# A change to a kernel

A Trainium2 kernel in Tile. Each change is traced through the code before it is run; then its result is given, and at the end why.

## The inputs

The reference program's inputs, by name, type and shape:

~~~text
L0_attn_x: float32 [8, 512, 256]
L0_attn_qkv_w: float32 [768, 256]
L0_attn_qkv_b: float32 [768]
L0_attn_w1w: float32 [64, 256]
L0_attn_w2w: float32 [64, 256]
L0_attn_r1w: float32 [64, 256]
L0_attn_r2w: float32 [64, 256]
L0_attn_memv_w: float32 [256, 256]
L0_attn_memv_b: float32 [256]
L0_attn_memg_w: float32 [16, 256]
L0_attn_memg_b: float32 [16]
L0_attn_mem_scale: float32 [16]
L0_attn_iter_mix: float32 []
L0_attn_out_w: float32 [256, 256]
L0_attn_out_b: float32 [256]
L0_attn_decay_logits: float32 [16]
L0_ffn_w1: float32 [4, 256, 1024]
L0_ffn_b1: float32 [4, 1024]
L0_ffn_w2: float32 [4, 1024, 256]
L0_ffn_b2: float32 [4, 256]
L0_ffn_wr: float32 [256, 4]
L0_ffn_br: float32 [4]
~~~

## The kernel

This version passes the check below. Parts that the changes do not touch are left out, as marked.

~~~python
from contextlib import ExitStack
import concourse.bass as bass
import concourse.tile as tile
from concourse import mybir
from concourse._compat import with_exitstack
from concourse.bass_types import dram_disjoint_views
from concourse.masks import make_identity
F32 = mybir.dt.float32
F32R = mybir.dt.float32r
BF16 = mybir.dt.bfloat16
I32 = mybir.dt.int32
AF = mybir.ActivationFunctionType
ALU = mybir.AluOpType
AX = mybir.AxisListType
PSUM = bass.MemoryType.PSUM
DRAM = bass.MemoryType.DRAM
P = 128
B, T, D, H, DH = 8, 512, 256, 16, 16
NC = T // P
KD = D // P
E, HID = 4, 1024
KH = HID // P
NL = 6
# ... lines 24 to 28 left out
NST = 4
ROW = 3 * DH
MAXROW = P - 2
VW = 32
GT = 256
ZONE = B * T + GT
# ... lines 35 to 41 stand in the diff
R_G, R_S, R_R, R_A, R_N = 0, 16, 32, 36, 37
L_W1, L_R1, L_W2, L_R2, L_G, L_U, L_N = 0, 96, 192, 288, 384, 400, 496
def f32(ap):
    return ap.bitcast(F32)
@with_exitstack
def tile_plucker_attention_moe(
    ctx: ExitStack,
    tc: tile.TileContext,
    x: bass.AP,
    wqk: bass.AP,
    wv: bass.AP,
    wm: bass.AP,
    wl: bass.AP,
    wo: bass.AP,
    qkb: bass.AP,
# ... lines 57 to 68 left out
):
    nc = tc.nc
    ET = mybir.EngineType
    keep = ctx.enter_context(tc.tile_pool(name="keep", bufs=1))
# ... lines 73 to 76 left out
    dram = ctx.enter_context(tc.tile_pool(name="dram", bufs=1, space=DRAM))
    lists = nc.dram_tensor("lists", (IDLE + GT, RW), F32, kind="Internal").ap()
    ways = dram_disjoint_views(lists, 2 * B * NC + E + 1)
    acc = nc.dram_tensor("acc", (B * T + GT, D), F32, kind="Internal").ap()
    bgd = dram.tile([E, P, 2, KH], F32, name="bgd")
# ... lines 82 to 86 left out
    with ExitStack() as sa:
        cons = sa.enter_context(tc.tile_pool(name="cons", bufs=1))
        sp_ = ExitStack()
        early = sp_.enter_context(tc.tile_pool(name="early", bufs=1, side="right"))
        px = sa.enter_context(tc.tile_pool(name="px", bufs=4))
        q1 = sa.enter_context(tc.tile_pool(name="q1", bufs=1))
        q2 = sa.enter_context(tc.tile_pool(name="q2", bufs=2))
# ... lines 94 to 101 left out
        ps_s = sa.enter_context(tc.tile_pool(name="ps_s", bufs=2, space=PSUM))
        ps_t = sa.enter_context(tc.tile_pool(name="ps_t", bufs=2, space=PSUM))
        ps_o = sa.enter_context(tc.tile_pool(name="ps_o", bufs=1, space=PSUM))
        def mm(name):
            return ps_mm.tile([P, 512], F32, tag="mm", name=name)
        xs = {}
        su = ExitStack()
        p1 = p2 = su.enter_context(tc.tile_pool(name="su", bufs=2, side="right"))
        def load_x(b):
            xs[b] = px.tile([P, NC, RW], F32, tag="x", name=f"x{b}")
            nc.sync.dma_start(
                out=xs[b][:, :, :D], in_=x[b * T : (b + 1) * T, :].rearrange("(c p) d -> p c d", p=P)
            )
        def by_rows(src):
            return src.rearrange("(k p) m -> p k m", p=P)
        def split_weight(src, n, name, eng, st=None, pool=early):
# ... lines 118 to 139 left out
        wps = mm("wps")
# ... lines 141 to 149 left out
        wo_s = split_weight(None, D, "wo", nc.vector, wof, cons)
        wr_sb = cons.tile([P, KD, E], F32, name="wr_sb")
        nc.sync.dma_start(out=wr_sb, in_=wr.rearrange("(k p) m -> p k m", p=P))
        b1g = keep.tile([P, E, 2, KH], F32, name="b1g")
        nc.sync.dma_start(out=b1g[:, :, 0, :], in_=b1.rearrange("p (e k) -> p e k", e=E))
# ... lines 155 to 160 stand in the diff
        causal = cons.tile([P, T], BF16, name="causal")
        nc.gpsimd.memset(causal, 0.0)
        nc.gpsimd.affine_select(
            out=causal[:, T - P :],
            in_=causal[:, T - P :],
            compare_op=ALU.is_ge,
            fill=-BIG,
            base=0,
            pattern=[[-1, P]],
            channel_multiplier=1,
# ... lines 171 to 179 stand in the diff
            base=0,
# ... lines 181 to 188 stand in the diff
        nc.gpsimd.memset(lower, 0.0)
        for e in range(1, E):
            nc.gpsimd.memset(lower[:, e, 0:e], 1.0)
        at_ = (tops, tops, mid, mid)
# ... lines 193 to 197 left out
        vps = [at_[2 * i].tile([P, NC, H, VW], F32, name=f"vp{i}") for i in range(2)]
# ... lines 199 to 201 left out
        mbr = early.tile([2, D], F32R, name="mbr")
        mbs = p1.tile([1, 2, D], F32R, name="mbs")
# ... lines 204 to 236 left out
        base = cons.tile([H, 2], F32, name="base")
# ... lines 238 to 244 left out
        for i in range(2):
# ... lines 246 to 259 left out
            for c in range(NC):
                at = (i * NC + c) * H
# ... lines 262 to 265 left out
        def three(ps, lhs, rhs, more=False):
# ... lines 267 to 276 left out
        p1, p2 = q1, q2
        e1 = sp_.enter_context(tc.tile_pool(name="e1", bufs=1, side="right"))
        e2 = sp_.enter_context(tc.tile_pool(name="e2", bufs=2, side="right"))
        pm = sp_.enter_context(tc.tile_pool(name="pm", bufs=4, side="right"))
        mems, scrs, xsps, vals = {}, {}, {}, {}
        def stack(b, g):
            at = (4 * b + g) % NST
# ... lines 284 to 300 left out
        def chain(fs, n=1):
            def one(i):
                fs[i]()
                if i + 1 < len(fs):
                    later(lambda: one(i + 1), n)
            later(lambda: one(0), n)
        def project(b):
            xb = xs[b][:, :, :D]
            xsp = xsps[b] = e1.tile([P, 2, KD, T], F32R, tag="xsp", name=f"xsp{b}")
            for cc in range(NC // 2):
# ... lines 311 to 317 left out
                def post(cc=cc, tp=tp):
                    cols = slice(cc * 2 * P, (cc + 1) * 2 * P)
                    tpv = tp.rearrange("p (k t) -> p k t", k=KD)
                    nc.scalar.copy(xsp[:, 0, :, cols], tpv)
                    def rest():
                        nc.vector.tensor_tensor(
                            xsp[:, 1, :, cols], tpv, f32(xsp[:, 0, :, cols]), ALU.subtract
                        )
                    return rest
                yield post
            for half in range(2):
                for m in (half, 2 + half):
# ... lines 330 to 335 left out
                    def post(m=m, ps=ps):
                        sp = e2.tile([P, 2, T], F32R, tag="qksp", name=f"qksp{b}_{m}")
                        bias = qkb_sb[:, m : m + 1]
                        nc.scalar.activation(sp[:, 0, :], ps, AF.Identity, bias=bias)
                        nc.scalar.activation(f32(sp[:, 1, :]), ps, AF.Identity, bias=bias)
                        scr = scrs[b, m] = dr.tile(
                            [8, ROW, T], F32, tag=f"scr{m}", name=f"scr{b}_{m}"
                        )
                        def rest():
                            nc.gpsimd.tensor_tensor(
                                sp[:, 1, :], f32(sp[:, 1, :]), f32(sp[:, 0, :]), ALU.subtract
                            )
                            for i, a in enumerate((0, 0, 1) if m < 2 else (0, 1, 0)):
                                nc.sync.dma_start(
                                    out=scr[:, i * DH : (i + 1) * DH, :], in_=f32(sp[:, a, :])
                                )
                        return rest
                    yield post
        def lines(b):
            xsp = xsps[b]
            pl = e1.tile([P, NC, L_N], F32, tag="pl", name=f"pl{b}")
            for c in range(NC):
# ... lines 358 to 363 left out
                def post(c=c, ps=ps):
                    nc.scalar.copy(pl[:, c, L_R1:], ps[:, : L_N - L_R1])
                    if c < NC - 1:
                        return
                    nc.gpsimd.memset(pl[0:1, 0, L_W1:L_R1], 0.0)
                    nc.sync.dma_start(
                        out=pl[1:P, :, L_W1:L_R1], in_=pl[0 : P - 1, :, L_U:]
                    )
                    nc.sync.dma_start(
                        out=pl[0:1, 1:NC, L_W1:L_R1], in_=pl[P - 1 : P, 0 : NC - 1, L_U:]
                    )
                    arg = vals[b, "arg"] = e2.tile([P, 2, NC, H], F32, tag="arg", name=f"arg{b}")
                    later(
                        lambda: nc.vector.tensor_tensor(
                            arg[:, 1], pl[:, :, L_G:L_U],
                            rowb[:, R_G : R_G + H].unsqueeze(1).to_broadcast([P, NC, H]), ALU.add,
                        ),
                        2,
                    )
                vals[b, "pl"] = pl
                yield post
        def remember(b):
            pl = vals.pop((b, "pl"))
            a1 = pl[:, :, L_W1:L_W2].rearrange("p c (g n) -> p c g n", n=6)
            a2 = pl[:, :, L_W2:L_G].rearrange("p c (g n) -> p c g n", n=6)
            G = 2 * H
            t1 = e1.tile([P, NC, G, NL], F32, tag="t1", name=f"t1_{b}")
            t2 = e1.tile([P, NC, G, NL], F32, tag="t2", name=f"t2_{b}")
# ... lines 392 to 405 left out
            pool.tensor_tensor(
                t2[:, :, :, 3:6], a1[:, :, :, 3:6], a2[:, :, :, 2:5], ALU.mult
            )
            yield
            lw = e1.tile([P, NC, H, NL], F32, tag="lw", name=f"lw{b}")
            lr = e1.tile([P, NC, H, NL], F32, tag="lr", name=f"lr{b}")
            pool.tensor_tensor(lw, t1[:, :, :H, :], t2[:, :, :H, :], ALU.subtract)
            yield
            for lo, hi in ((0, 3), (3, 0)):
                pool.tensor_tensor(
                    lr[:, :, :, lo : lo + 3],
                    t1[:, :, H:, hi : hi + 3],
                    t2[:, :, H:, hi : hi + 3],
                    ALU.subtract,
# ... lines 420 to 431 stand in the diff
                    lambda: nc.vector.tensor_reduce(rn[:, 1, :], sqs[1], AX.X, ALU.add),
                    lambda: nc.vector.tensor_scalar(rn, rn, 1e-24, None, ALU.max),
                    lambda: nc.vector.reciprocal(rn, rn),
                ]
            )
            yield
            full = [P, NC, H, NL]
            sw = e1.tile([P, NC, H], F32, tag="sw", name=f"sw{b}")
# ... lines 440 to 500 stand in the diff
            each = [P, NC, H]
            sg = e1.tile(each, F32, tag="sg", name=f"sg{b}")
            gated = e2.tile([P, NC], F32, tag="gated", name=f"gated{b}")
            nc.vector.tensor_scalar(mix, lr, al[:, 1:2], None, ALU.mult)
            chain(
                [
                    lambda: nc.vector.scalar_tensor_tensor(
                        mix.rearrange(flat), rdm.rearrange(flat), al[:, 0:1], mix.rearrange(flat),
                        ALU.mult, ALU.add,
                    ),
                    lambda: pool.tensor_tensor(mix, mix, rdm, ALU.mult),
# ... lines 512 to 544 left out
        def values(b):
            xsp = xsps.pop(b)
            vp = vps[b % 2]
            for c in range(NC):
# ... lines 549 to 556 left out
                def post(c=c, ps=ps):
                    nc.scalar.copy(
                        vp[:, c, :, 0:DH], ps[:, :D].rearrange("p (h d) -> p h d", d=DH)
                    )
                    mems[b, c] = pm.tile([P, D], F32, tag="mem", name=f"mem{b}_{c}")
                    nc.scalar.copy(mems[b, c], ps[:, D:])
                    at = xs[b][:, c, :D]
                    nc.gpsimd.tensor_tensor(at, at, cvec, ALU.add)
                yield post
        lows = {}
        def scores(b, h):
            at, p, r = (4 * b + h // 4) % NST, h % 4 // 2, h % 2
# ... lines 569 to 590 left out
        def greatest(b, g):
            at = (4 * b + g) % NST
# ... lines 593 to 601 left out
            def post():
                lt = p2.tile([32, P], F32R, tag="lt", name=f"lt{b}_{g}")
                nc.scalar.copy(lt, tp[:32, :P])
                nc.sync.dma_start(
                    out=f32(qst[at][MAXROW:]).rearrange("s i j t -> s (i j t)"), in_=f32(lt)
                )
# ... lines 608 to 612 left out
        def weigh(b, g):
            at = (4 * b + g) % NST
            pts = {}
            def bank(i, heads):
# ... lines 617 to 635 left out
                if (i, heads) in ((0, (3,)), (1, (3,)), (2, (1, 3))):
                    for _, at0 in SHARE[i]:
                        diag = pts[i][:, :, at0 : at0 + P]
                        nc.gpsimd.affine_select(
                            out=diag, in_=diag, compare_op=ALU.is_ge, fill=0.0,
                            base=0, pattern=[[0, 4], [1, P]], channel_multiplier=-1,
# ... lines 642 to 644 left out
                    outs[b, g, "ps"] = ps_o.tile([P, T], F32, tag="o", name=f"o{b}_{g}")
# ... lines 646 to 664 left out
            def turn(c):
                tp = mm(f"otp{b}_{c}")
                for g in range(4):
                    nc.tensor.transpose(
                        tp[:, g * P : (g + 1) * P], outs[b, g][:, c * P : (c + 1) * P], ident
                    )
                def after():
                    tv = tp.rearrange("p (h w) -> p h w", w=VW)
                    rr = p2.tile([P, H, 1], F32, tag="rr", name=f"rr{b}_{c}")
                    nc.vector.reciprocal(rr, tv[:, :, DH : DH + 1])
                    so[c] = p2.tile([P, D], F32, tag="so", name=f"so{b}_{c}")
                    nc.vector.tensor_tensor(
                        so[c].rearrange("p (h d) -> p h d", h=H), tv[:, :, :DH],
                        rr.to_broadcast([P, H, DH]), ALU.mult,
                    )
                return after
# ... lines 681 to 714 left out
                        sq = p1.tile([P, D], BF16, tag="sq", name=f"sqy{b}_{i}")
# ... lines 716 to 747 left out
        def route(b):
            row = xs[b]
# ... lines 750 to 789 left out
            def choose():
# ... lines 791 to 796 left out
                nc.gpsimd.iota(
                    row[:, :, R_ID : R_ID + 1].bitcast(I32), pattern=[[P, NC], [0, 1]],
                    base=b * T, channel_multiplier=1,
# ... lines 800 to 824 left out
            def gates2():
                nc.vector.reciprocal(top, top)
                got = row[:, :, R_GATE : R_GATE + E]
# ... lines 828 to 843 left out
            at = p2.tile([P, 2, NC], I32, tag="at", name=f"at{b}")
            def places():
                place = p2.tile(few, F32, tag="place", name=f"place{b}")
# ... lines 847 to 852 left out
                for k in range(2):
# ... lines 854 to 857 left out
                    nc.vector.tensor_reduce(atf[:, k, :], mine, AX.X, ALU.add)
                nc.vector.tensor_copy(at, atf)
            yield places
            for c in range(NC):
                for k in range(2):
                    nc.gpsimd.indirect_dma_start(
                        out=ways[(b * NC + c) * 2 + k],
                        out_offset=bass.IndirectOffsetOnAxis(ap=at[:, k, c : c + 1], axis=0),
                        in_=row[:, c, :],
                        in_offset=None,
                    )
                    yield
        w2r, csum = [], []
        def expert_weights(pool, raws):
# ... lines 872 to 922 stand in the diff
            lo, hi = ((0, LEAD), (LEAD, G))[i]
            n = hi - lo
# ... lines 925 to 931 stand in the diff
            until = small([P, E + 1], "until")
            past = small([P, n, E], "past")
            ge = small([P, n], "ge")
            skip = small([P, E], "skip")
            row0 = small([P, n], "row0")
            reg = small([P, 2, n], "reg", I32)
            pick = small([P, n, E], "pick")
            tables[i] = (lo, reg, pick)
# ... lines 940 to 951 stand in the diff
                )
                v.tensor_reduce(groups, full, AX.X, ALU.add)
            def cut():
                if i == 1:
                    v.tensor_tensor(groups, groups, used[:, :E], ALU.subtract)
# ... lines 957 to 993 left out
        TG = GT // P
        view = "(c p) d -> p c d"
        def idle_rows():
            idle = late["idle"]
# ... lines 998 to 1000 left out
            for e in range(E):
# ... lines 1002 to 1005 left out
                nc.sync.dma_start(
                    out=ways[2 * B * NC + e][bass.ds(end, GT), :].rearrange(view, p=P), in_=idle
                )
        late = {}
        group = {}
        ended = []
        accs = dram_disjoint_views(acc, TG)
        fins = dram_disjoint_views(out, TG)
        def reg_of(g, i, engine, most):
            lo, reg, _ = tables[int(g >= LEAD)]
            return nc.values_load(
                reg[0:1, i, g - lo : g - lo + 1], engines=[engine], min_val=0, max_val=most
            )
        def fetch_rows(g):
            xg = late["xg"][g % 6]
# ... lines 1021 to 1043 stand in the diff
            xg = group[g]["xg"]
            prev = late["f2"].tile([P, TG, D], F32, tag="prev", name=f"prev{g}")
            for c in range(TG):
                nc.gpsimd.indirect_dma_start(
                    out=prev[:, c, :], out_offset=None,
                    in_=acc[: LEAD_B * T, :] if g < LEAD else acc[:, :], in_offset=ids(g, c),
                )
            lo, _, pick = tables[int(g >= LEAD)]
            mine = late["f2"].tile([P, TG, E], F32, tag="fmine", name=f"fmine{g}")
            nc.vector.tensor_tensor(
                mine, xg[:, :, R_GATE : R_GATE + E],
                pick[:, g - lo : g - lo + 1, :].to_broadcast([P, TG, E]), ALU.mult,
            )
            gate = late["f2"].tile([P, TG], F32, tag="gate", name=f"gate{g}")
            nc.vector.tensor_reduce(gate, mine, AX.X, ALU.add)
            group[g].update(prev=prev, gate=gate)
        def turn(g):
            xg = group[g]["xg"]
            tp = mm(f"xt{g}").rearrange("p (k t) -> p k t", k=KD)
            for k in range(KD):
                for i in range(TG):
                    nc.tensor.transpose(
                        tp[:, k, i * P : (i + 1) * P], xg[:, i, k * P : (k + 1) * P], ident
                    )
            xsp = late["f2"].tile([P, 2, KD, GT], F32R, tag="xgs", name=f"xgs{g}")
            nc.scalar.copy(xsp[:, 0], tp)
            nc.vector.tensor_tensor(xsp[:, 1], tp, f32(xsp[:, 0]), ALU.subtract)
# ... lines 1071 to 1083 stand in the diff
            gr["hf"][m] = hf = late["f3"].tile([P, GT], F32, tag="hf", name=f"hf{g}_{m}")
            nc.scalar.activation(hf, ps, AF.Gelu, bias=gr["bg"][:, 0, m : m + 1])
        def lead(g, m):
            gr = group[g]
            bg, hf = gr["bg"], gr["hf"].pop(m)
            gr["hs"][m] = hs = late["f6"].tile([P, 2, GT], F32R, tag="hs", name=f"hs{g}_{m}")
            nc.scalar.activation(hs[:, 0, :], hf, AF.Identity, bias=bg[:, 1, m : m + 1])
            nc.vector.scalar_tensor_tensor(
                hs[:, 1, :], hf, bg[:, 1, m : m + 1], f32(hs[:, 0, :]), ALU.add, ALU.subtract
            )
        def outputs(g, m):
# ... lines 1095 to 1104 stand in the diff
                    nc.tensor.matmul(
                        gr["ps"][:, c * D : (c + 1) * D], lhsT=hs[:, a, c * P : (c + 1) * P],
                        rhs=w2r[0][:, bass.ds(gr["e"], 1), w, m, :].rearrange("p e d -> p (e d)"),
                        start=(c == 0 and m == 0 and n == 0),
                        stop=(c == TG - 1 and m == KH - 1 and n == 2),
                    )
        def add(g):
            gr = group[g]
            gr["z"] = z = late["f2"].tile([P, TG, D], F32, tag="z", name=f"z{g}")
            for c in range(TG):
                nc.vector.scalar_tensor_tensor(
                    z[:, c, :], gr["ps"][:, c * D : (c + 1) * D], gr["gate"][:, c : c + 1],
                    gr["prev"][:, c, :], ALU.mult, ALU.add,
                )
                nc.gpsimd.indirect_dma_start(
                    out=accs[c], out_offset=ids(g, c), in_=z[:, c, :], in_offset=None
                )
        def finish(g):
            gr = group[g]
# ... lines 1124 to 1146 left out
            for c in range(TG):
# ... lines 1148 to 1150 left out
                for p in first:
                    tc.add_manual_dep(
                        store.ins, p.ins.name,
                        mybir.DependencyInfo(
                            mybir.DependencyClass.Sync, mybir.DependencyReason.DATA
                        ),
                        reason="a row's results in their order",
                    )
# ... lines 1159 to 1170 stand in the diff
                if before_ is not None:
                    lead(*before_)
                before_ = (g, m) if g < G else None
# ... lines 1174 to 1227 stand in the diff
        }
        def step(kind, b):
            if not 0 <= b < B:
                return
            if (kind, b) not in work:
                work[kind, b] = made[kind](b)
            f = next(work[kind, b], None)
            if f is not None:
                later(f)
        def aux(names, b, h):
            settle()
            for k in names:
# ... lines 1240 to 1243 left out
                elif k in "OR":
                    step(k, b - (2 if k == "R" and h < 8 else 1))
                elif k == "r":
                    step("R", b - 2)
                elif k == "W":
                    if "W" in work:
                        f = next(work["W"], None)
                        if f is not None:
                            later(f)
                elif k in "gG":
                    q = 4 * b + h // 4 - 1
                    if 0 <= q < 4 * B:
                        if k == "g":
                            work["G", q] = greatest(q // 4, q % 4)
                        f = next(work["G", q])
# ... lines 1259 to 1306 stand in the diff
                    if i == 0:
                        turns[w] = weigh(w // 4, w % 4)
                    for bank in BANKS[(0, 3, 6, 8)[i] : (3, 6, 8, 10)[i]]:
                        banks.append((turns[w][0], bank))
                    if i == 3:
                        sums.append((turns[w][1], 0))
# ... lines 1313 to 1318 stand in the diff
                        banks[j][0](*banks[j][1])
                    next(tri, None)
# ... lines 1321 to 1327 stand in the diff
            for s in range(SWITCH, END):
                slot(s)
            settle()
            heavy.close()
            late["f1"] = sa.enter_context(tc.tile_pool(name="f1", bufs=1, reuse_waits="tile"))
            for k, n in (("f2", 2), ("f3", 3), ("f6", 6)):
                late[k] = sa.enter_context(tc.tile_pool(name=k, bufs=n, reuse_waits="tile"))
# ... lines 1335 to 1341 stand in the diff
                base=B * T, channel_multiplier=1,
            )
            nc.sync.dma_start(out=acc[B * T :, :].rearrange(view, p=P), in_=late["idle"][:, :, :D])
# ... lines 1345 to 1354 stand in the diff
                assert not pending
                yield from idle_rows()
                for f in table(1):
                    f()
                    yield
                late["done"] = True
# ... lines 1361 to 1368 stand in the diff
    comps = [0, 1, 2, 3, 1, 2]
    def lines(w):
        return w.reshape(H, 4, D)[:, comps, :].reshape(H * 6, D)
    qkv_w, qkv_b = a["attn_qkv_w"], a["attn_qkv_b"]
    arrays = {
        "x": a["attn_x"].reshape(B * T, D),
# ... lines 1375 to 1402 left out
def kernel(**inputs):
# ... lines 1404 to 1407 left out
    for name, v in arrays_of(inputs).items():
        feeds[f"in_{name}"] = v
        dt = mybir.dt.from_np(v.dtype)
        args.append(nc.dram_tensor(f"in_{name}", v.shape, dt, kind="ExternalInput").ap())
    args.append(nc.dram_tensor("out_y", (B * T + GT, D), F32, kind="ExternalOutput").ap())
# ... lines 1413 to 1416 left out
~~~

## The check

Each version is built for the chip and then run in the instruction-level simulator with its race detector on. The run must end, and the outputs must be finite and agree with the reference within bounds. A version can fail by a data race, a semaphore race, a deadlock, NaN or inf, wrong values, a read of memory that it has not written, or a refusal by the build. The simulator fills memory that was never written with NaN and refuses most reads of bytes that still belong to an earlier tile. Tile gives a tile its slot at its first write; tiles of one tag take their slots in the order in which the code first writes them, while other ready work may be reordered; a deadlock over slots is found when the kernel is built.

## Change 1, to the kernel above

~~~diff
--- before.py
+++ after.py
@@ -35,7 +35,7 @@
 G = 2 * B * T // GT + E - 1
 IDLE = E * ZONE
 NG = B * T // GT
-LEAD, LEAD_B = 10, 6
+LEAD, LEAD_B = 14, 5
 assert LEAD <= (2 * LEAD_B * T - E * (GT - 1)) // GT
 RW = 264
 R_GATE, R_ID = D, D + E
@@ -155,6 +155,15 @@
         gel = keep.tile([P, E, KH], F32, name="gel")
         nc.scalar.activation(gel, b1g[:, :, 0, :], AF.Gelu)
         nc.vector.tensor_scalar(b1g[:, :, 1, :], gel, -1.0, None, ALU.mult)
+        gelr = keep.tile([P, 2, E, KH], F32R, name="gelr")
+        nc.vector.tensor_copy(gelr[:, 0], gel)
+        nc.vector.tensor_tensor(gelr[:, 1], gel, f32(gelr[:, 0]), ALU.subtract)
+        numi = cons.tile([P, G], I32, name="numi")
+        nc.gpsimd.iota(numi, pattern=[[1, G]], base=0, channel_multiplier=0)
+        nums = cons.tile([P, G], F32, name="nums")
+        nc.gpsimd.tensor_copy(nums, numi)
+        steps = cons.tile([P, NG], F32, name="steps")
+        nc.gpsimd.tensor_scalar(steps, nums[:, :NG], float(GT), None, ALU.mult)
         nc.sync.dma_start(out=bgd.rearrange("e p s k -> p e s k"), in_=b1g)
         vb_sb = cons.tile([P, KD], F32, name="vb_sb")
         nc.sync.dma_start(out=vb_sb, in_=vb)
@@ -171,9 +180,9 @@
         )
         ones = cons.tile([P, P], F32, name="ones")
         nc.gpsimd.memset(ones, 1.0)
-        before = cons.tile([P, P], F32, name="before")
+        tri = p1.tile([P, P], F32, tag="tri", name="tri")
         nc.gpsimd.affine_select(
-            out=before,
+            out=tri,
             in_=ones,
             compare_op=ALU.is_gt,
             fill=0.0,
@@ -181,8 +190,12 @@
             pattern=[[1, P]],
             channel_multiplier=-1,
         )
+        before = early.tile([P, P], F32R, name="before")
+        nc.gpsimd.tensor_copy(before, tri)
+        onesr = early.tile([P, P], F32R, name="onesr")
+        nc.gpsimd.tensor_copy(onesr, ones)
         before_b = cons.tile([P, P], BF16, name="before_b")
-        nc.gpsimd.tensor_copy(before_b, before)
+        nc.gpsimd.tensor_copy(before_b, tri)
         ones_b = cons.tile([P, P], BF16, name="ones_b")
         nc.gpsimd.memset(ones_b, 1.0)
         lower = cons.tile([P, E, E], F32, name="lower")
@@ -420,12 +433,13 @@
                 )
             yield
             rn = e1.tile([P, 2, NC * H], F32, tag="rn", name=f"rn{b}")
-            NO = H * NL * NL
+            both = [P, 2, NC, H, NL]
+            rdm_mix = e1.tile(both, F32, tag="t2", name=f"rdm_mix{b}")
+            rdm, mix = rdm_mix[:, 0], rdm_mix[:, 1]
             sqs = []
             for i, ln in enumerate((lw, lr)):
-                sq = e2.tile([P, NO], F32, tag="ou", name=f"sq{b}_{i}")[:, : NC * H * NL]
-                sqs.append(sq.rearrange("p (c n) -> p c n", n=NL))
-                nc.scalar.square(sq.rearrange("p (c h n) -> p c h n", c=NC, h=H), ln)
+                nc.scalar.square(rdm_mix[:, i], ln)
+                sqs.append(rdm_mix[:, i].rearrange("p c h n -> p (c h) n"))
             chain(
                 [
                     lambda: nc.vector.tensor_reduce(rn[:, 0, :], sqs[0], AX.X, ALU.add),
@@ -440,61 +454,73 @@
             pool.tensor_tensor(
                 sw, rn[:, 0, :].rearrange("p (c h) -> p c h", h=H), dec[:, 1], ALU.mult
             )
-            both = [P, 2, NC, H, NL]
             lws_lrd = e1.tile(both, F32, tag="t1", name=f"lws_lrd{b}")
             lws, lrd = lws_lrd[:, 0], lws_lrd[:, 1]
-            rdm_mix = e1.tile(both, F32, tag="t2", name=f"rdm_mix{b}")
-            rdm, mix = rdm_mix[:, 0], rdm_mix[:, 1]
             pool.tensor_tensor(lws, lw, sw.unsqueeze(3).to_broadcast(full), ALU.mult)
+            HF, NO = H // 2, H // 2 * NL * NL
+            mat = [P, HF, NL, NL]
             ous = {}
-            def outer(c):
-                ous[c] = ou = e2.tile([P, NO], F32, tag="ou", name=f"ou{b}_{c}")
-                mat = [P, H, NL, NL]
+            cuts = e1.tile([P, 3, 2, NO], F32R, tag="pl", name=f"cuts{b}")
+            cuts = [cuts[:, i] for i in range(3)]
+            cuts.append(e1.tile([P, 2, NO], F32R, tag="cut", name=f"cut{b}"))
+            got, n_cut = {}, [0]
+            def split(key, x, eng):
+                got[key] = at = cuts[n_cut[0] % 4]
+                n_cut[0] += 1
+                chain(
+                    [
+                        lambda: nc.scalar.copy(at[:, 0, :], x),
+                        lambda: eng.tensor_tensor(at[:, 1, :], x, f32(at[:, 0, :]), ALU.subtract),
+                    ]
+                )
+            def ahead(i):
+                if i >= 2 * NC:
+                    return
+                hf, c = divmod(i, NC)
+                if c > 1:
+                    if c == 2:
+                        ous["run"] = e1.tile([P, NO], F32, tag="run", name=f"run{b}_{hf}")
+                    run = ous["run"]
+                    pool.tensor_tensor(run, run if c > 2 else ous[i - 2, 0], ous[i - 1, 0], ALU.add)
+                    split((i, 1), run, nc.vector)
+                hs = slice(hf * HF, (hf + 1) * HF)
+                ous[i, 0] = ou = e2.tile([P, NO], F32, tag="ou", name=f"ou{b}_{i}")
                 pool.tensor_tensor(
-                    ou.rearrange("p (h i j) -> p h i j", h=H, i=NL),
-                    lws[:, c].unsqueeze(3).to_broadcast(mat),
-                    lw[:, c].unsqueeze(2).to_broadcast(mat),
+                    ou.rearrange("p (h i j) -> p h i j", h=HF, i=NL),
+                    lws[:, c, hs].unsqueeze(3).to_broadcast(mat),
+                    lw[:, c, hs].unsqueeze(2).to_broadcast(mat),
                     ALU.mult,
                 )
-            yield
-            outer(0)
+                split((i, 0), ou, pool)
+            yield
+            ahead(0)
             pool.tensor_tensor(lrd, lr, dec[:, 0].unsqueeze(3).to_broadcast(full), ALU.mult)
             yield
-            run = None
-            for c in range(NC):
-                ou = ous.pop(c)
-                for hf in range(2):
-                    cols = slice(hf * (NO // 2), (hf + 1) * (NO // 2))
-                    ps = mm(f"cum{b}_{c}_{hf}")
-                    nc.tensor.matmul(
-                        ps[:, : NO // 2], lhsT=before, rhs=ou[:, cols],
-                        start=True, stop=(run is None),
-                    )
-                    if run is not None:
+            ahead(1)
+            yield
+            for i in range(2 * NC):
+                hf, c = divmod(i, NC)
+                ps = mm(f"cum{b}_{hf}")[:, :NO]
+                parts = [(before, got[i, 0])]
+                if c > 0:
+                    parts.append((onesr, got[(i, 1) if c > 1 else (i - 1, 0)]))
+                n = 2 * len(parts)
+                for lhsT, x in parts:
+                    for k in range(2):
+                        n -= 1
                         nc.tensor.matmul(
-                            ps[:, : NO // 2], lhsT=ones, rhs=run[:, cols], start=False, stop=True
+                            ps, lhsT=lhsT, rhs=x[:, k],
+                            start=(lhsT is before and k == 0), stop=(n == 0),
                         )
-                    if (c, hf) in ((0, 0), (1, 1), (2, 0)):
-                        outer(c + 1)
-                    if (c, hf) == (0, 1):
-                        run = ou
-                    if (c, hf) == (1, 0):
-                        new = e1.tile([P, NO], F32, tag="run", name=f"run{b}")
-                        pool.tensor_tensor(new, run, ou, ALU.add)
-                    if (c, hf) == (1, 1):
-                        run = new
-                    if (c, hf) == (2, 1):
-                        pool.tensor_tensor(run, run, ou, ALU.add)
-                    def post(c=c, hf=hf, ps=ps):
-                        pv = ps[:, : NO // 2].rearrange("p (h i j) -> p h i j", h=H // 2, i=NL)
-                        hs = slice(hf * (H // 2), (hf + 1) * (H // 2))
-                        nc.vector.tensor_tensor(
-                            pv, pv,
-                            lrd[:, c, hs, :].unsqueeze(2).to_broadcast([P, H // 2, NL, NL]),
-                            ALU.mult,
-                        )
-                        nc.vector.tensor_reduce(rdm[:, c, hs, :], pv, AX.X, ALU.add)
-                    yield post
+                def post(i=i, c=c, hf=hf, ps=ps):
+                    ahead(i + 2)
+                    hs = slice(hf * HF, (hf + 1) * HF)
+                    pv = ps.rearrange("p (h i j) -> p h i j", h=HF, i=NL)
+                    nc.vector.tensor_tensor(
+                        pv, pv, lrd[:, c, hs, :].unsqueeze(2).to_broadcast(mat), ALU.mult
+                    )
+                    nc.vector.tensor_reduce(rdm[:, c, hs, :], pv, AX.X, ALU.add)
+                yield post
             flat = "p c h n -> p (c h n)"
             arg = vals.pop((b, "arg"))
             score = arg[:, 0].rearrange("p c h -> p (c h)")
@@ -872,51 +898,53 @@
             w2r.append(pool.tile([P, E, 2, KH, D], F32R, name="w2r"))
             csum.append(pool.tile([P, D], F32, name="csum"))
             w, cs = w2r[0], csum[0]
-            bb = keep.tile([E, D], F32, name="b2b") if 0 else raws.tile([E, D], F32, tag="b2b", bufs=1, name="b2b")
-            parts = raws.tile([P, 2, D], F32, tag="cparts", bufs=1, name="cparts")
-            n = 1
-            pieces = [(e, q) for e in range(E) for q in range(KH // n)]
+            late["spare"] = px.tile([P, NC, RW], F32, tag="x", name="spare")
+            bb = raws.tile([E, D], F32, name="b2b")
+            pieces = [(e, q) for e in range(E) for q in range(KH)]
             got = {}
             def load(i):
                 e, q = pieces[i]
-                got[i] = raws.tile([P, n, D], F32, tag="raw", name=f"w2raw{e}_{q}")
+                got[i] = late["spare"][:, i % 4, :D]
                 nc.sync.dma_start(
                     out=got[i],
-                    in_=w2[e].rearrange("(m p) d -> p m d", p=P)[:, q * n : (q + 1) * n, :],
-                )
-            load(0)
-            load(1)
+                    in_=w2[e].rearrange("(m p) d -> p m d", p=P)[:, q, :],
+                )
+            for i in range(4):
+                load(i)
             nc.sync.dma_start(out=bb, in_=b2)
             yield
             for i, (e, q) in enumerate(pieces):
                 raw = got.pop(i)
-                ms = slice(q * n, (q + 1) * n)
-                nc.scalar.copy(w[:, e, 0, ms, :], raw)
-                for k in range(n):
-                    by, part = gel[:, e, q * n + k : q * n + k + 1], parts[:, i % 2, :]
-                    if i < 2:
-                        nc.vector.tensor_scalar(part, raw[:, k, :], by, None, ALU.mult)
-                    else:
-                        nc.vector.scalar_tensor_tensor(
-                            part, raw[:, k, :], by, part, ALU.mult, ALU.add
-                        )
+                nc.scalar.copy(w[:, e, 0, q, :], raw)
                 nc.vector.tensor_tensor(
-                    w[:, e, 1, ms, :], raw, f32(w[:, e, 0, ms, :]), ALU.subtract
-                )
-                if i + 2 < len(pieces):
-                    load(i + 2)
+                    w[:, e, 1, q, :], raw, f32(w[:, e, 0, q, :]), ALU.subtract
+                )
+                if i + 4 < len(pieces):
+                    load(i + 4)
                 if i % 2:
                     yield
             ps = mm("csum")
-            for i in range(2):
-                nc.tensor.matmul(
-                    ps[:, :D], lhsT=ones, rhs=parts[:, i, :], start=(i == 0), stop=False
-                )
+            n = 3 * len(pieces)
+            for i, (e, q) in enumerate(pieces):
+                for a, k in ((0, 0), (0, 1), (1, 0)):
+                    n -= 1
+                    nc.tensor.matmul(
+                        ps[:1, :D], lhsT=gelr[:, a, e, q : q + 1], rhs=w[:, e, k, q, :],
+                        start=(i + a + k == 0), stop=(n == 0),
+                    )
+                if i % 4 == 3 and n:
+                    yield
+            row = raws.tile([1, D], F32, name="csrow")
+            def post():
+                nc.vector.tensor_copy(row, ps[:1, :D])
+            yield post
+            yield
+            ps = mm("csums")
+            nc.tensor.matmul(ps[:, :D], lhsT=ones[:1, :], rhs=row, start=True, stop=False)
             nc.tensor.matmul(ps[:, :D], lhsT=ones[:E, :], rhs=bb, start=False, stop=True)
-            def post():
+            def post2(ps=ps):
                 nc.vector.tensor_copy(cs, ps[:, :D])
-            yield post
-        steps = cons.tile([P, NG], F32, name="steps")
+            yield post2
         used = cons.tile([P, E + 1], F32, name="used")
         tables = {}
         def table(i):
@@ -925,7 +953,7 @@
             pool = late["f1"] if i else cons
             def small(shape, name, dt=F32):
                 return pool.tile(shape, dt, name=f"{name}{i}")
-            num = small([P, n], "num")
+            num = nums[:, :n]
             count = small([P, E], "count")
             full = small([P, E, NG], "full")
             groups = small([P, E], "groups")
@@ -940,12 +968,10 @@
             wide, long = [P, E, NG], [P, n, E]
             v = nc.vector
             def whole():
-                nc.gpsimd.iota(reg[:, 0, :], pattern=[[1, n]], base=0, channel_multiplier=0)
                 v.tensor_tensor(count, ends, starts, ALU.subtract)
                 if i == 0:
                     v.tensor_scalar(count, count, float(1 - GT), None, ALU.add)
             def fill():
-                v.tensor_copy(num, reg[:, 0, :])
                 v.tensor_tensor(
                     full, count.unsqueeze(2).to_broadcast(wide),
                     steps.unsqueeze(1).to_broadcast(wide), ALU.is_gt,
@@ -1021,23 +1047,30 @@
             at = reg_of(g, 0, ET.SP, IDLE)
             nc.sync.dma_start(out=xg, in_=lists[bass.ds(at, GT), :].rearrange(view, p=P))
             group[g] = dict(xg=xg, hs={}, hf={})
-        def fetch_weights(g):
+        PARTS = [(k, half) for half in range(2) for k in range(KD)]
+        def fetch_weights(g, i):
             gr = group[g]
-            gr["w1g"], gr["raw"], gr["bg"] = late["w1g"][g % 2], late["raw"], late["bg"][g % 4]
-            e = reg_of(g, 1, ET.SP, E - 1)
+            if i == 0:
+                gr["bg"] = late["bg"][g % 4]
+                gr["e"] = reg_of(g, 1, ET.SP, E - 1)
+                nc.sync.dma_start(
+                    out=gr["bg"], in_=bgd[bass.ds(gr["e"], 1)].rearrange("e p s k -> p (e s) k")
+                )
+            k, half = PARTS[i]
             nc.sync.dma_start(
-                out=gr["raw"], in_=w1[bass.ds(e, 1)].rearrange("e (k p) h -> p (e k) h", p=P)
-            )
-            nc.sync.dma_start(
-                out=gr["bg"], in_=bgd[bass.ds(e, 1)].rearrange("e p s k -> p (e s) k")
+                out=late["raw"][i],
+                in_=w1[bass.ds(gr["e"], 1)].rearrange("e (k p) h -> p (e k) h", p=P)[
+                    :, k, half * (HID // 2) : (half + 1) * (HID // 2)
+                ],
             )
         def ids(g, c):
             return bass.IndirectOffsetOnAxis(
                 ap=group[g]["xg"][:, c, R_ID : R_ID + 1].bitcast(I32), axis=0
             )
-        def split(g, k, half):
+        def split(g, i):
+            k, half = PARTS[i]
             cols = slice(half * (HID // 2), (half + 1) * (HID // 2))
-            w1g, raw = group[g]["w1g"], group[g]["raw"][:, k, cols]
+            w1g, raw = late["w1g"][g % 2], late["raw"][i]
             nc.scalar.copy(w1g[:, 0, k, cols], raw)
             nc.vector.tensor_tensor(w1g[:, 1, k, cols], raw, f32(w1g[:, 0, k, cols]), ALU.subtract)
         def gather(g):
@@ -1071,13 +1104,12 @@
             group[g]["xsp"] = xsp
         def hidden(g, m):
             gr = group[g]
-            pool, tag = ((ps_s, "s"), (ps_t, "t"))[m % 2]
-            ps = pool.tile([P, T], F32, tag=tag, name=f"h{g}_{m}")[:, :GT]
+            ps = late["h"][(g * KH + m) % 3][:, :GT]
             n = 0
             for k in range(KD):
                 for w, a in ((0, 0), (0, 1), (1, 0)):
                     nc.tensor.matmul(
-                        ps, lhsT=gr["w1g"][:, w, k, m * P : (m + 1) * P],
+                        ps, lhsT=late["w1g"][g % 2][:, w, k, m * P : (m + 1) * P],
                         rhs=gr["xsp"][:, a, k, :], start=(n == 0), stop=(n == 3 * KD - 1),
                     )
                     n += 1
@@ -1095,10 +1127,7 @@
             gr = group[g]
             if m == 0:
                 gr["e"] = reg_of(g, 1, ET.PE, E - 1)
-                if g % 2:
-                    gr["ps"] = mm(f"y{g}")
-                else:
-                    gr["ps"] = ps_o.tile([P, T], F32, tag="o", name=f"y{g}")
+                gr["ps"] = late["y"][g % 2]
             hs = gr["hs"].pop(m)
             for c in range(TG):
                 for n, (a, w) in enumerate(((0, 0), (0, 1), (1, 0))):
@@ -1159,12 +1188,12 @@
                 ended.append(store)
             group.pop(g)
             yield
+        SPLITS = (3, 4, 7, 1)
         LAGY = 4
-        HALVES = [(k, half) for half in range(2) for k in range(KD)]
         def experts():
-            fin = iter(())
+            fins_ = []
             before_ = None
-            for s in range(G * KH + LAGY + 8):
+            for s in range(G * KH + 20):
                 g, m = divmod(s, KH)
                 if g < G:
                     hidden(g, m)
@@ -1174,54 +1203,101 @@
                 n = s - LAGY
                 if 0 <= n < G * KH:
                     outputs(*divmod(n, KH))
-                if g + 1 < G:
-                    if m == 1:
-                        fetch_weights(g + 1)
-                    if m == 2 and g + 2 < G:
-                        fetch_rows(g + 2)
-                    if m >= 5:
-                        split(g + 1, *HALVES[m - 5])
-                    if m == 5:
-                        turn(g + 1)
-                if m == 0 and 0 < g < G:
-                    split(g, *HALVES[3])
-                g -= 1
-                if 0 <= g:
-                    if m == LAGY:
-                        add(g)
-                        fin = finish(g)
-                    if m == LAGY + 1:
-                        next(fin)
-                        if g + 1 < G:
-                            gather(g + 1)
-                    if m > LAGY + 1:
-                        next(fin)
+                if m == 0 and g + 2 < G:
+                    fetch_rows(g + 2)
+                if m in SPLITS:
+                    i = SPLITS.index(m)
+                    to = g + 1 if m > 2 else g
+                    if 0 < to < G:
+                        split(to, i)
+                        if to + 1 < G:
+                            fetch_weights(to + 1, i)
+                if m == 5 and g + 1 < G:
+                    turn(g + 1)
+                if m == LAGY and 0 <= g - 1 < G:
+                    add(g - 1)
+                    fins_.append(finish(g - 1))
+                if m == LAGY + 1 and 0 <= g - 1 < G:
+                    next(fins_[0])
+                    if g < G:
+                        gather(g)
+                if m in (0, 2) and fins_:
+                    next(fins_[0])
+                    if m == 2:
+                        fins_.pop(0)
                 yield
         LAG = 6
         SWITCH = 16 * (B - 1) + 14
         END = 16 * B + LAG + 2
+        FIRST = """
+            X m m
+            X m m
+            X m m
+            X m m
+            g,m X G,L
+            m L L
+            L X -
+            - M M
+            g,M M,m m,G
+            M M M
+            V V -
+            M M M
+            g,V M M,G
+            V M M
+            - M M
+            M - M
+        """
         PLAN = """
-            gX m G,R
-            X m m
-            L,R m r
-            m L,r X
-            g,m L,r X,G
-            L X,r -
-            X m,r M
-            m,r M V,W
-            g,O,M O G,V,W,M
-            O O,M O,r,W
-            O,M V,W O
-            O,M O O,W
-            g,M O,r G,O,W
-            M V,W M
-            M R M,W
-            M,W - R,W
+            gX X G,R
+            m,X L L
+            m,R L L
+            X r -
+            gX,m r,M,m M,G
+            X,r M M
+            M r M
+            r M V
+            g,O O V,G
+            O O,M O,M,r
+            O r,M O,V
+            O,M O O,M
+            g,O,r M O,G
+            M V M
+            - R,M -
+            M - R,M
         """
-        PLAN = [
-            [[k for k in place if k not in ",-"] for place in line.split()]
-            for line in PLAN.strip().splitlines()
-        ]
+        LAST = """
+            g - G,R
+            m - -
+            m,R - r
+            - r -
+            g m m,G
+            W r W
+            W r W
+            W r W
+            g,O,W O G,O,W
+            O,W r W
+            O,W O,W O
+            O,W O O,W
+            g,O,W O,W G,O,W
+            W W r
+            W R W
+            W - R
+            g,W W,R G,W
+            W W W
+            W R W
+            W r W
+            r W r
+            W r W
+            r - r
+            - r -
+        """
+        FIRST, PLAN, LAST = (
+            [
+                [[k for k in place if k not in ",-"] for place in line.split()]
+                for line in plan.strip().splitlines()
+            ]
+            for plan in (FIRST, PLAN, LAST)
+        )
         work = {}
         made = {
             "X": project, "L": lines, "V": values, "M": remember, "O": post, "R": route
@@ -1259,48 +1335,49 @@
                         if f is not None:
                             later(f)
         with tc.manual_schedule(engines={ET.PE, ET.Activation, ET.DVE, ET.Pool}):
-            for k in "X X - L X L X L L S X X V V M M V M M V M M M - - - - M M M M M M".split():
+            for k in "X X - L X L X L L S X X V V M M V M M V M M M - - - - M M M".split():
                 if k == "S":
                     stack(0, 0)
                     stack(0, 1)
                 aux(k.strip("-S"), -1, 0)
-            stepi = cons.tile([P, NG], I32, name="stepi")
-            nc.gpsimd.iota(stepi, pattern=[[GT, NG]], base=0, channel_multiplier=0)
-            nc.vector.tensor_copy(steps, stepi)
             turns = {}
             def slot(s):
                 b, h = divmod(s, 16)
                 q = s + LAG
-                if h == 0 and b + 1 < B:
-                    load_x(b + 1)
+                if s == 0:
+                    load_x(1)
+                if h == 13 and b + 2 < B:
+                    load_x(b + 2)
                 if q % 4 == 0 and 8 <= q < 16 * B:
                     stack(q // 16, q % 16 // 4)
-                if s == 16 * (B - 1) + 7:
+                if s == 16 * (B - 1) + 5:
                     sp_.close()
                     last = sa.enter_context(
                         tc.tile_pool(name="last", bufs=1, side="right", reuse_waits="tile")
                     )
                     raws = sa.enter_context(
-                        tc.tile_pool(name="raws", bufs=2, side="right", reuse_waits="tile")
+                        tc.tile_pool(name="raws", bufs=1, side="right", reuse_waits="tile")
                     )
                     work["W"] = expert_weights(last, raws)
-                if s == 16 * (B - 1) + 8:
-                    chain(table(0))
+                if s == 16 * (LEAD_B + 1) + 4:
+                    chain(table(0), 4)
                 if s == SWITCH:
                     top.close()
                     fw = sa.enter_context(
                         tc.tile_pool(name="fw", bufs=1, side="right", reuse_waits="tile")
                     )
                     late["w1g"] = [fw.tile([P, 2, KD, HID], F32R, name="w1g0")]
-                    late["raw"] = fw.tile([P, KD, HID], F32, name="raw")
+                    late["raw"] = [fw.tile([P, HID // 2], F32, name=f"raw{i}") for i in range(4)]
                     two = px.tile([P, NC, RW], F32, tag="x", name="xg01")
                     late["xg"] = [two[:, i * TG : (i + 1) * TG, :] for i in range(2)]
                     late["bg"] = [fw.tile([P, 2, KH], F32, name=f"bg{i}") for i in range(4)]
                     fetch_rows(0)
-                    fetch_weights(0)
+                    for i in range(4):
+                        fetch_weights(0, i)
                     fetch_rows(1)
-                if 0 <= s - SWITCH - 6 < 4:
-                    split(0, *HALVES[s - SWITCH - 6])
+                if 0 <= s - SWITCH - 3 < 4:
+                    split(0, s - SWITCH - 3)
+                    fetch_weights(1, s - SWITCH - 3)
                 banks, sums = [], []
                 w, i = divmod(s - LAG, 4)
                 if 0 <= w < 4 * B:
@@ -1313,6 +1390,7 @@
                 if i < 2 and 0 <= w - 1 < 4 * B:
                     sums.append((turns[w - 1][1], 1 + i))
                 tri = scores(b, h) if b < B else iter(())
+                plan = (PLAN if b else FIRST)[h] if b < B - 1 else LAST[s - 16 * (B - 1)]
                 for j in range(3):
                     settle()
                     if j < len(banks):
@@ -1321,7 +1399,7 @@
                     if j == 1:
                         for f, a in sums:
                             f(a)
-                    aux(PLAN[h][j] + ["W"] * (b == B), b, h)
+                    aux(plan[j], b, h)
             for s in range(SWITCH):
                 slot(s)
         with tc.manual_schedule():
@@ -1335,7 +1413,7 @@
             f1 = late["f1"]
             late["w1g"].append(f1.tile([P, 2, KD, HID], F32R, name="w1g1"))
             late["xg"] += [f1.tile([P, TG, RW], F32, name=f"xg{i}") for i in range(2, 6)]
-            late["idle"] = px.tile([P, NC, RW], F32, tag="x", name="idle")[:, :TG, :]
+            late["idle"] = late["spare"][:, :TG, :]
             nc.gpsimd.memset(late["idle"], 0.0)
             nc.gpsimd.iota(
                 late["idle"][:, :, R_ID : R_ID + 1].bitcast(I32), pattern=[[P, TG], [0, 1]],
@@ -1345,10 +1423,18 @@
             nc.sync.dma_start(
                 out=ways[-1][IDLE : IDLE + GT, :].rearrange(view, p=P), in_=late["idle"]
             )
+            late["h"] = [
+                pool.tile([P, T], F32, tag=tag, name=f"h{i}")
+                for i, (pool, tag) in enumerate(((ps_s, "s"), (ps_s, "s"), (ps_t, "t")))
+            ]
+            late["y"] = [
+                pool.tile([P, T], F32, tag=tag, name=f"y{i}")
+                for i, (pool, tag) in enumerate(((ps_t, "t"), (ps_o, "o")))
+            ]
             turn(0)
             gather(0)
             def rest():
-                for k in "rOrOOOOOOOOOOO..............RRR......R.RRRRRRRR":
+                for k in "rOrOOOOOOOOOOO..............R..R..R.......R..R..R..R..R..R..R..R..R.":
                     aux(k.replace(".", ""), B, 15)
                     yield
                 settle()
@@ -1361,8 +1447,7 @@
             left = rest()
             for s, _ in enumerate(experts()):
                 assert "done" in late or s < (LEAD - 2) * KH
-                for _ in range(2):
-                    next(left, None)
+                next(left, None)
 def arrays_of(inputs):
     import numpy as np
     a = {k.split("_", 1)[1]: np.asarray(v) for k, v in inputs.items()}
~~~

### Trace

1. The hunks, in order.
- LEAD, LEAD_B become 14, 5.
- New `gelr` (keep, F32R), `numi`, `nums`, `steps` built early; `tri` in `p1`.
- `before`, `onesr` become F32R tiles in `early`.
- `remember`: squares go into `rdm_mix` (tag "t2"), `cuts` reuses tag "pl", and `ahead`/`split`/`got` feed eight matmul steps.
- `expert_weights`: raws come from `late["spare"]` (px tag "x"); `csum` becomes 96 matmuls with M=1 over several steps.
- `table`: `num = nums[:, :n]`.
- `fetch_weights`/`split` go in quarters; `raw` is four tiles.
- `hidden` and `outputs` use fixed PSUM tiles `late["h"]`, `late["y"]`.
- `experts`: new `SPLITS`, `fins_`.
- `PLAN` is split into `FIRST`, `PLAN`, `LAST`.
- Slots: x loaded two batches ahead, pools closed two slots earlier, `table(0)` at slot 100.
- Tail: `idle` is `spare`; `rest` is stretched and stepped once per iteration.

2. Constants. (2·5·512 − 4·255)//256 = 4100//256 = 16, so `LEAD <= ...` holds with 14. G = 35, NG = 16, so `nums[:, :NG]` is in range. Lead groups gather from `acc[: LEAD_B * T]`, 2560 rows, and `ends` at slot 100 should cover batches 0 to 4 only. Batch 5's route steps first come at b=6, h=14 and 15, while `chain(table(0), 4)` reads `ends` in its first function about two slots after h=4. Closed.

3. `remember`, cuts. `split` calls in order give (0,0)→0, (1,0)→1, (2,1)→2, (2,0)→3, (3,1)→0, (3,0)→1. Slot 0 is rewritten by `ahead(3)`, called in post(1); its last readers are the matmuls of i=1, already issued. Are the deferred copies emitted before the matmul of i=2? With a settle in `slot` and one in `aux`, post(0) runs at the first settle after step 0, the copy at the second, the subtract at the third, which is the `settle()` opening the place of step 2 at the earliest. In the single-settle prelude, `- - - -` covers (0,0) if the left-out start of `remember` holds one yield. Closed as far as printed.

4. Tag "pl" (e1, bufs=1): `cuts` of b must be done before `lines(b+1)` writes `pl`. Batch b gets 18 M at b−1 in PLAN, then m four times; for batch 0 the split is 10 and 12, also 22. The visible yields are seven before the eight posts. With at most three hidden yields the posts end by step 18, before L at row 1 of PLAN (row 4 of FIRST). Size: 3·2·288·4 = 6912 bytes against 4·496·4 = 7936. It fits.

5. `csum` holds a bank over W steps 18 to 25 while other `mm` tiles may be taken. The slots come from a free pool, so other tiles can use the remaining banks if there are any; `ps_mm`'s size is left out. Operands: lhsT [128,1], rhs [128,256], output `ps[:1, :D]`, both F32R in SBUF, 256 columns in one bank. The Trainium skill does not say that M=1 is barred.
`gelr` is written early by `tensor_copy` and the subtract. W needs 1+16+7+3 = 27 steps; LAST has 35.

6. Experts. `split(to, i)` at m=3,4,7 of g and m=1 of g+1 precedes `hidden` of its halves (m=0 and m=4). `fetch_weights(to + 1, i)` follows the split that frees `raw[i]`, and group[g+2] exists since m=0. `gr["e"]` is set for SP, then for PE at `outputs` m=0, after the last quarter fetch at m=1 of the previous group. The `finish` of g−1 is stepped at m=5, 0, 2, three times as before, then popped; the last at G·8+10 is inside G·8+20. `rest` is 68 letters plus idle rows and table functions, under 96. Closed.

7. PSUM after the loop: h0, h1 in "s", h2 and y0 in "t", y1 in "o" fill 2, 2 and 1 slots. `add(g)` at m=4 reads `y[g%2]`, while the next group writes the other bank. Closed.

8. Route steps, since the plans decide how often each generator is advanced. In `route`, `yield places` is followed by 4·2 = 8 indirect DMAs, each with its own `yield`; so eight steps after places are needed. Some of the earlier yields are left out. The tail for batch 7 gives a count: old `RRR......R.RRRRRRRR` and new `R..R..R.......R` plus eight R both make 12 = 4 + 8.
The new PLAN for a middle batch: rows 14 and 15 of b+1, then R at rows 0 and 2, then r at rows 3, 4, 5, 6, 7, 9, 10, 12, which is 2+2+8 = 12. It matches, and the last comes at h=12, one slot before `load_x(b + 2)` reuses that x slot.

9. Batch 5 crosses into LAST. At b=6: rows 14 and 15 of PLAN, two. At b=7: R in rows 0 and 2; r in rows 2, 3, 5, 6, 7, 9 and 13, seven. Rows 14 and 15 carry R with h≥8, hence batch 6. From b=8 on, `step("R", b - 2)` is batch 6, and the tail's `r` also means batch 6. Total for batch 5: 2+2+7 = 11, and nothing later advances it.
Batch 6: rows 14, 15, 16, 18, then r 1+2+1+2+1 = 7, plus two in the tail, 13. Only batch 5 is one short of 12. The old plan gave batch 5 13.

10. Does route need 12, or would 11 do? The stages before `places` are left out, so this is not fully proven. The gap after three R in both tail strings, then one R, then eight, fits three stages, places, and eight DMAs. PLAN's eight r after the R of row 2 fits the same. If so, the DMA for c=3, k=1 of batch 5, `out=ways[(b * NC + c) * 2 + k]`, is never issued.

11. Effect. `ends` already counts these 128 second-choice rows, so `table(1)` makes groups that cover them, while `idle_rows` writes only from `end` on. `fetch_rows(g)` for some g ≥ 14 then reads rows of `lists` that nobody wrote. Their ids are fill bits, used as offsets by `gather` and the scatter. This would be a read of unwritten memory, with NaN downstream.

12. Weighing. The cuts, weights and expert rotation close on printed lines. The certain count is 11 against the 12 implied elsewhere; the hidden yields leave room for 11 being enough. Second is the `csum` bank held over other `mm` tiles, third the M=1 F32R operand. The forecast is a failure by reading list rows that were never written, NaN being the nearest alternative label.

Verdict before the run: it reads memory that it has not written, or goes out of bounds (chance of passing: 36 in 100).

### Result

The version produced NaN or inf.

~~~text
NonfiniteError: lists has 4752 nan elements, 7.03125%
~~~

## Trying a fix

Steps 8 to 11 found it: batch 5 gets 2+2+7 = 11 route steps against the 12 implied elsewhere. The message fits: 4752 is 18 rows of `RW` 264, and 7.03125% makes the read 67584 elements, one `GT` by `RW` fetch. `LAST` needs one more `r`, before slot 126 reuses x5's place.

~~~diff
--- before.py
+++ after.py
@@ -1271,5 +1271,5 @@
             m,R - r
             - r -
-            g m m,G
+            g m,r m,G
             W r W
             W r W
~~~

An `r` in row 4 of `LAST` gives batch 5 twelve steps, so its DMA for c=3, k=1 is issued and every row counted in `ends` is written. It falls after the fourth step in row 2, and the last step stays in row 13, before `two` takes the x slot. Batches 6 and 7 keep 13 and 12. The build already passed. What remains open is the hidden count of stages and wrong values that the NaN hid, such as in `csum`. Chance of passing: 82 in 100.

The patched version passed the check.

The run confirms that twelve route steps are enough for batch 5, where eleven were not. The try took the twelve from step 10's reading of left-out stages, and the pass bears it out. The patch cures the fault: the last scatter is now issued, with nothing of the change given up. `LAST` and the tail string need no other mending, since batches 6 and 7 had enough steps. The patched version was not run on a chip.

## Why change 1 failed

The rule comes from the code: `route(b)` must be advanced until its last scatter is issued, before the loads that rely on it. Before the change one `PLAN` served every batch and gave batch 5 its full 2+2+8 steps: R in rows 14, 15, 0 and 2, then eight r. The fault would be there on a chip too: whatever bytes the unwritten rows hold would serve as gates and scatter ids (not run).

The trace in hindsight. The forecast was right in its cause; the run reported it as NaN, which step 12 kept as the "nearest alternative label". Steps 9 and 10 decided it, by the count for batch 5 and the scatter that it leaves out. Step 9 is false in "The old plan gave batch 5 13": it gave 12. Step 4's 18+4 = 22 stands by the printed rows. Step 10 rested on the left-out stages before `places`; the added r settles that twelve are enough and eleven are not. Steps 3 and 4 rested on hidden yields. The "about two slots" in step 2 is not borne out by the printed lines: a slot calls `settle()` six times, so a delay of 4, if it counts those calls, is less than one slot; `later` is left out, and the conclusion on `ends` holds either way. The `csum` bank and the M=1 operand also stand in the patched version, so the simulator accepts them; on a chip, not run.

To carry over. When a hand-written step plan is rewritten, count for each batch how often its generator is advanced, above all where a batch crosses from one plan table to another, and compare with the yields up to its last DMA.
